# A change to a kernel

A Trainium2 kernel in raw Bass. Each change is traced through the code before it is run; then its result is given, and at the end why.

## The inputs

From the reference program:

~~~python
kernel_name = 'mk_sandwich_d1_jaxref_r2_a8ec8b'
~~~

The reference program's inputs, by name, type and shape:

~~~text
L0_attn_x: float32 [8, 2048, 512]
L0_attn_Wq: float32 [512, 512]
L0_attn_bq: float32 [512]
L0_attn_Wk: float32 [512, 512]
L0_attn_bk: float32 [512]
L0_attn_Wv: float32 [512, 512]
L0_attn_bv: float32 [512]
L0_attn_Wo: float32 [512, 512]
L0_attn_bo: float32 [512]
L0_ffn_attn_mask: bool [2048, 2048]
L0_ffn_Wg: float32 [512, 16]
L0_ffn_Wq: float32 [16, 512, 64]
L0_ffn_bq: float32 [16, 64]
L0_ffn_Wkv: float32 [16, 512, 128]
L0_ffn_bkv: float32 [16, 128]
L0_ffn_Wo: float32 [16, 64, 512]
L0_ffn_bo: float32 [512]
L0_ffn_ln_g: float32 [512]
L0_ffn_ln_b: float32 [512]
~~~

## The kernel

This version passes the check below. Lines that stand in the diff are not repeated here, as marked.

~~~python
from contextlib import ExitStack
import concourse.bass as bass
from concourse import mybir
F32 = mybir.dt.float32
F32R = mybir.dt.float32r
ALU = mybir.AluOpType
ACT = mybir.ActivationFunctionType
AX = mybir.AxisListType
P = 128
B, S, E = 8, 2048, 512
H = 16
D = E // H
EC = E // P
NT = B * S // P
NV = NT // 2
EPS = 1e-5
SCALE = 1.0 / float(D) ** 0.5
OFF = -float(2 ** 100)
DMA = 16
def fused(nc, xa, xr, wq, wk, wv, wo, wq0, wk0, wv0, bo, ln_g, ln_b, v_d, out):
    with ExitStack() as ctx:
        def sb(name, shape, dt=F32):
            return ctx.enter_context(nc.sbuf_tensor(name, shape, dt))
        def sem(name):
            return ctx.enter_context(nc.semaphore(name))
        def bank(name):
            return ctx.enter_context(nc.psum_tensor(name, [P, E], F32))
        wk_hi, wk_lo = sb("wk_hi", [P, EC, E], F32R), sb("wk_lo", [P, EC, E], F32R)
# ... lines 29 to 37 stand in the diff
        g_row = sb("g_row", [P, E])
        b_row = sb("b_row", [P, E])
        minus_half = sb("minus_half", [P, 2])
        x_in = [sb(f"x_in{i}", [P, 2, E]) for i in range(2)]
        xn = [sb(f"xn{i}", [P, E]) for i in range(2)]
        xT_hi = [sb(f"xT_hi{i}", [P, EC, P], F32R) for i in range(2)]
# ... lines 44 to 51 stand in the diff
        pT = [sb(f"pT{i}", [P, 16, 32]) for i in range(2)]
        top = sb("top", [P, 16, 2])
        total = sb("total", [P, 16, 2])
# ... lines 55 to 82 stand in the diff
        aggr_done = {k: sem(f"aggr_done{k}") for k in "XABC"}
        var_done = {k: sem(f"var_done{k}") for k in "XABC"}
        root_done = {k: sem(f"root_done{k}") for k in "XABC"}
        minus_done = {k: sem(f"minus_done{k}") for k in "XABC"}
        shift_done = {k: sem(f"shift_done{k}") for k in "XABC"}
        xn_done = sem("xn_done")
        t_ready = sem("t_ready")
        xhi_done = sem("xhi_done")
        xlo_done = sem("xlo_done")
        k_ready = sem("k_ready")
        q_ready = sem("q_ready")
        v_ready = sem("v_ready")
        s_ready = sem("s_ready")
        o_ready = sem("o_ready")
        y_ready = sem("y_ready")
        kT_done = sem("kT_done")
        qT_done = sem("qT_done")
        vtok_done = sem("vtok_done")
        v_stored = [sem(f"v_stored{i}") for i in range(2)]
        v_moved = [sem(f"v_moved{i}") for i in range(2)]
        k_moved = [sem(f"k_moved{i}") for i in range(2)]
        p_moved = [sem(f"p_moved{i}") for i in range(2)]
        top_done = sem("top_done")
        sub_done = sem("sub_done")
        exp_done = sem("exp_done")
        total_done = sem("total_done")
        inv_done = sem("inv_done")
        norm_done = sem("norm_done")
        pT_done = sem("pT_done")
        ohi_done = sem("ohi_done")
        olo_done = sem("olo_done")
        lny_done = sem("lny_done")
        x1_done = sem("x1_done")
        lnx_done = sem("lnx_done")
        zg_done = sem("zg_done")
        z_done = sem("z_done")
# ... lines 119 to 126 stand in the diff
        def pair(v):
            return 0 <= v < NV
        block = ctx.enter_context(nc.Block())
        @block.sync
        def _(sp):
# ... lines 132 to 158 stand in the diff
                    if t >= 2:
                        sp.wait_ge(o_ready, t - 1)
                    sp.dma_start(v_key[t % 2][:, :, :],
                                 v_d[t % 2].rearrange("(r w) (h d) -> (w h) r d", w=8, d=D)).then_inc(v_moved[t % 2], DMA)
                t = s
                if tile(t):
                    sp.wait_ge(kT_done, t + 1)
# ... lines 166 to 175 stand in the diff
                    sp.wait_ge(pT_done, t + 1)
# ... lines 177 to 186 stand in the diff
                    if 2 <= v < NV:
                        sp.wait_ge(xn_done, 2 * (v - 1))
                        load_x(v)
                else:
                    v = (s - 2) // 2
                    if 2 <= v < NV:
                        sp.wait_ge(x1_done, 2 * (v - 1))
                        load_r(v)
                t = s
                if tile(t):
                    sp.wait_ge(vtok_done, t + 1)
                    if t >= 2:
                        sp.wait_ge(v_moved[t % 2], DMA * (t // 2))
                    sp.dma_start(v_d[t % 2], v_tok[t % 2][:, :]).then_inc(v_stored[t % 2], DMA)
            for i in range(2):
                sp.wait_ge(stored[i], NV // 2 * DMA)
        @block.gpsimd
        def _(pool):
            def root(k, v):
                pool.wait_ge(var_done[k], v + 1)
                nc.gpsimd.tensor_tensor(rs[k][:, v % 2, :], ve[k][:, :], minus_half[:, :], ALU.pow).then_inc(root_done[k], 1)
            for k in "kqv":
                nc.gpsimd.memset(w_0[k][0:1, 0, :], 0.0)
# ... lines 210 to 234 stand in the diff
                    root("A", v)
                t = s - 1
                if tile(t):
                    pool.wait_ge(inv_done, t + 1)
                    nc.gpsimd.tensor_tensor(probs[t % 2][:, :, :, :].rearrange("p i u k -> p (i u) k"),
                                            probs[t % 2][:, :, :, :].rearrange("p i u k -> p (i u) k"),
                                            inv[t % 2][:, :, :].rearrange("p i u -> p (i u)").unsqueeze(2).to_broadcast([P, 32, H]),
                                            ALU.mult).then_inc(norm_done, 1)
                v = (s - 4) // 2
                if s % 2 == 0 and pair(v):
# ... lines 245 to 251 stand in the diff
                    root("B", v)
                    for j in range(2):
                        pool.wait_ge(zg_done, 2 * v + j + 1)
                        nc.gpsimd.tensor_tensor(z[:, j, :], z[:, j, :], b_row[:, :], ALU.add).then_inc(z_done, 1)
                v = (s - 6) // 2
                if s % 2 == 0 and pair(v):
# ... lines 258 to 264 stand in the diff
                    if v >= 2:
                        pool.wait_ge(xn_done, 2 * (v - 1))
                    root("X", v)
        @block.vector
        def _(dve):
            def moments(k, v, scale=1.0, eps=EPS):
                dve.wait_ge(stats_done[k], 2 * (v + 1))
                if v:
                    dve.wait_ge(minus_done[k], v)
                for j in range(2):
                    nc.vector.bn_aggr(mv[k][:, j, :], st[k][:, j, :]).then_inc(aggr_done[k], 1)
                dve.wait_ge(aggr_done[k], 2 * (v + 1))
                if v:
                    dve.wait_ge(root_done[k], v)
                if scale == 1.0:
                    nc.vector.tensor_scalar(ve[k][:, :], mv[k][:, :, 1], eps, None, ALU.add).then_inc(var_done[k], 1)
                else:
# ... lines 282 to 288 stand in the diff
            def even_out(n, k):
                dve.wait_ge(w_loaded[k], 3 * DMA)
                nc.vector.tensor_tensor(raw[k][:, 0, :], raw[k][:, 0, :], w_0[k][:, 0, :], ALU.subtract).then_inc(w_even, 1)
                nc.vector.tensor_tensor(raw[k][:, 1:EC, :], raw[k][:, 1:EC, :],
# ... lines 293 to 353 stand in the diff
                    nc.vector.tensor_reduce(total[:, :, :].rearrange("p i u -> p (i u)"),
                                            probs[t % 2][:, :, :, :].rearrange("p i u k -> p (i u) k"), AX.X, ALU.add
                                            ).then_inc(total_done, 1)
                    dve.wait_ge(total_done, 2 * t + 1)
                    nc.vector.reciprocal(total[:, :, :], total[:, :, :]).then_inc(total_done, 1)
# ... lines 359 to 371 stand in the diff
                    if t >= 2:
                        dve.wait_ge(p_moved[t % 2], 4 * DMA * (t // 2))
                    nc.vector.transpose(pT[t % 2][:, :, :], probs[t % 2][:, :, :, :].rearrange("p i u k -> p i (u k)")
                                        ).then_inc(pT_done, 1)
                v = (s + 4) // 2
                if s % 2 == 0 and 1 <= v < NV:
                    x_moments(v)
                t = s
                if tile(t):
                    dve.wait_ge(q_ready, t + 1)
                    if t >= 2:
                        dve.wait_ge(s_ready, t - 1)
                    nc.vector.transpose(qT[t % 2][:, :, :].rearrange("p n h -> p h n"),
                                        ps_q[:, :].rearrange("p (h d) -> p h d", d=D)).then_inc(qT_done, 1)
                v = (s - 5) // 2
                if s % 2 == 1 and pair(v):
                    for j in range(2):
                        dve.wait_ge(lnx_done, 2 * v + j + 1)
                        nc.vector.tensor_tensor(z[:, j, :], z[:, j, :], g_row[:, :], ALU.mult).then_inc(zg_done, 1)
        @block.scalar
        def _(act):
            def shift(k, v):
                act.wait_ge(aggr_done[k], 2 * (v + 1))
                nc.scalar.activation(nm[k][:, :], mv[k][:, :, 0], ACT.Copy, scale=-1.0).then_inc(minus_done[k], 1)
                act.wait_ge(minus_done[k], v + 1)
                act.wait_ge(root_done[k], v + 1)
                for j in range(2):
                    nc.scalar.activation(sh[k][:, v % 2, j:j + 1], nm[k][:, j:j + 1], ACT.Identity,
                                         scale=rs[k][:, v % 2, j:j + 1]).then_inc(shift_done[k], 1)
            def scaled(dst, src, k, v, j):
                act.wait_ge(shift_done[k], 2 * (v + 1))
                return nc.scalar.activation(dst, src, ACT.Identity, bias=sh[k][:, v % 2, j:j + 1], scale=rs[k][:, v % 2, j:j + 1])
            def normalise(t):
                if t >= 2:
# ... lines 406 to 412 stand in the diff
                if k == "o":
# ... lines 414 to 420 stand in the diff
                    act.wait_ge(t_ready, t + 1)
                    nc.scalar.activation(xT_hi[t % 2][:, :, :], ps_t[:, :].rearrange("p (c n) -> p c n", n=P), ACT.Copy
                                         ).then_inc(xhi_done, 1)
# ... lines 424 to 430 stand in the diff
                    act.wait_ge(sub_done, t + 1)
                    nc.scalar.activation(probs[t % 2][:, :, :, :], probs[t % 2][:, :, :, :], ACT.Exp, scale=SCALE
                                         ).then_inc(exp_done, 1)
                t = s + 2
                if 2 <= t < NT:
                    normalise(t)
# ... lines 437 to 464 stand in the diff
        @block.tensor
        def _(pe):
            def transposes(t):
                pe.wait_ge(xn_done, t + 1)
                if t:
                    pe.wait_ge(xlo_done, t)
                for c in range(EC):
                    mm = nc.tensor.transpose(ps_t[:, c * P:(c + 1) * P], xn[t % 2][:, c * P:(c + 1) * P], ident[:, :])
                mm.then_inc(t_ready, 1)
            def project(t, ps, w_hi, w_lo, ready):
                x_hi, x_lo = xT_hi[t % 2], xT_lo[t % 2]
                for x, w in ((x_hi, w_hi), (x_lo, w_hi), (x_hi, w_lo)):
                    for e in range(EC):
# ... lines 478 to 484 stand in the diff
                    transposes(t)
                t = s - 1
                if tile(t):
                    pe.wait_ge(qT_done, t + 1)
                    pe.wait_ge(k_moved[t % 2], 4 * DMA * (t // 2 + 1))
                    if t:
                        pe.wait_ge(sub_done, t)
# ... lines 492 to 501 stand in the diff
                    pe.wait_ge(v_moved[t % 2], DMA * (t // 2 + 1))
                    pe.wait_ge(p_moved[t % 2], 4 * DMA * (t // 2 + 1))
                    if t:
# ... lines 505 to 547 stand in the diff
    v_d = nc.dram_tensor("v_d", (2, P, E), F32, kind="Internal").ap()
    fused(nc, xa, xr, wq, wk, wv, wo, wq0, wk0, wv0, bo, ln_g, ln_b, v_d, out)
def kernel(**inputs):
    import numpy as np
    from concourse import bacc
    from concourse.bass_utils import run_bass_kernel_spmd
    x = np.asarray(inputs["L0_attn_x"])
    laid = {"xa": x.reshape(B, 8, 2, 4, 2, 4, 4, E).transpose(0, 1, 5, 6, 3, 4, 2, 7).reshape(NV, P, 2, E),
            "xr": x.reshape(B, H, 8, 2, 4, 2, E).transpose(0, 2, 4, 5, 1, 3, 6).reshape(NV, P, 2, E)}
    for n in "qkv":
        w = np.asarray(inputs[f"L0_attn_W{n}"]).T
        laid[f"w{n}0"] = w[0]
        laid[f"w{n}"] = np.concatenate([np.asarray(inputs[f"L0_attn_b{n}"])[None], w[1:]]).reshape(EC, P, E).transpose(1, 0, 2)
    laid["wo"] = np.asarray(inputs["L0_attn_Wo"]).T.reshape(4, EC, D, E).transpose(0, 2, 1, 3).reshape(P, EC, E)
    laid["bo"] = inputs["L0_attn_bo"]
    laid["ln_g"], laid["ln_b"] = inputs["L0_ffn_ln_g"], inputs["L0_ffn_ln_b"]
    order = ["xa", "xr", "wq", "wk", "wv", "wo", "wq0", "wk0", "wv0", "bo", "ln_g", "ln_b"]
    arrays = {f"in_{n}": np.ascontiguousarray(laid[n]) for n in order}
    nc = bacc.Bacc("TRN2", target_bir_lowering=False, num_devices=1)
    args = [nc.dram_tensor(n, a.shape, mybir.dt.from_np(a.dtype), kind="ExternalInput").ap()
            for n, a in arrays.items()]
    out = nc.dram_tensor("out_0", (NV, P, 2, E), F32, kind="ExternalOutput").ap()
    build(nc, *args, out)
    got = run_bass_kernel_spmd(nc, [arrays], core_ids=[0])
    y = got.results[0]["out_0"].reshape(B, 8, 4, 2, H, 2, E)
    return np.ascontiguousarray(y.transpose(0, 4, 1, 5, 2, 3, 6)).reshape(B, S, E)
~~~

## The check

Each version is built for the chip and then run in the instruction-level simulator with its race detector on. The run must end, and the outputs must be finite and agree with the reference within bounds. A version can fail by a data race, a semaphore race, a deadlock, NaN or inf, wrong values, a read of memory that it has not written, or a refusal by the build. The simulator fills memory that was never written with NaN and refuses most reads of bytes that still belong to an earlier tile.

## Change 1, to the kernel above

~~~diff
--- before.py
+++ after.py
@@ -29,9 +29,7 @@
         wq_hi, wq_lo = sb("wq_hi", [P, EC, E], F32R), sb("wq_lo", [P, EC, E], F32R)
         wv_hi, wv_lo = sb("wv_hi", [P, EC, E], F32R), sb("wv_lo", [P, EC, E], F32R)
         wo_hi, wo_lo = sb("wo_hi", [P, EC, E], F32R), sb("wo_lo", [P, EC, E], F32R)
-        bo_raw = sb("bo_raw", [2 * D, E])
-        bo_split = sb("bo_split", [P, E], F32R)
-        ones = sb("ones", [P, P], F32R)
+        bo_row = sb("bo_row", [P, E])
         ident = sb("ident", [P, P])
         block_of = sb("block_of", [P, 4, 2])
         own = sb("own", [P, 2])
@@ -44,8 +42,8 @@
         xT_lo = [sb(f"xT_lo{i}", [P, EC, P], F32R) for i in range(2)]
         kT = [sb(f"kT{i}", [P, 32, H]) for i in range(2)]
         qT = [sb(f"qT{i}", [P, 32, H]) for i in range(2)]
-        k_bd = [sb(f"k_bd{i}", [P, 4, E]) for i in range(2)]
-        p_bd = [sb(f"p_bd{i}", [P, 4, E]) for i in range(2)]
+        k_bd = sb("k_bd", [P, 2, 2, E])
+        p_bd = sb("p_bd", [P, 2, 2, E])
         v_tok = [sb(f"v_tok{i}", [P, E]) for i in range(2)]
         v_key = [sb(f"v_key{i}", [P, 16, D]) for i in range(2)]
         probs = [sb(f"probs{i}", [P, 16, 2, H]) for i in range(2)]
@@ -55,28 +53,30 @@
         inv = [sb(f"inv{i}", [P, 16, 2]) for i in range(2)]
         oT_hi = [sb(f"oT_hi{i}", [P, EC, P], F32R) for i in range(2)]
         oT_lo = [sb(f"oT_lo{i}", [P, EC, P], F32R) for i in range(2)]
-        res = [sb(f"res{i}", [P, 2, E]) for i in range(2)]
-        x1 = [sb(f"x1_{i}", [P, 2, E]) for i in range(2)]
+        res = sb("res", [P, 2, 2, E])
+        x1 = sb("x1", [P, 3, 2, E])
         z = sb("z", [P, 2, E])
-        o_sb = [sb(f"o_sb{i}", [P, 2, E]) for i in range(2)]
+        o_sb = sb("o_sb", [P, 2, 2, E])
         st = {k: sb(f"st{k}", [P, 2, 6]) for k in "XABC"}
         mv = {k: sb(f"mv{k}", [P, 2, 2]) for k in "XABC"}
         ve = {k: sb(f"ve{k}", [P, 2]) for k in "XABC"}
         rs = {k: sb(f"rs{k}", [P, 2, 2]) for k in "XABC"}
         nm = {k: sb(f"nm{k}", [P, 2]) for k in "XABC"}
         sh = {k: sb(f"sh{k}", [P, 2, 2]) for k in "XABC"}
-        ps_t, ps_k, ps_q, ps_v = bank("ps_t"), bank("ps_k"), bank("ps_q"), bank("ps_v")
-        ps_s, ps_o = bank("ps_s"), bank("ps_o")
-        ps_y = [bank(f"ps_y{i}") for i in range(2)]
+        ps_t, ps_kv, ps_q, ps_y = bank("ps_t"), bank("ps_kv"), bank("ps_q"), bank("ps_y")
+        ps_s = ctx.enter_context(nc.psum_tensor("ps_s", [P, 2, E], F32))
+        ps_o = ctx.enter_context(nc.psum_tensor("ps_o", [P, 2, E], F32))
         w_loaded = {k: sem(f"w{k}_loaded") for k in "kqvo"}
         w0_loaded = sem("w0_loaded")
         w_even = sem("w_even")
         w_cast = sem("w_cast")
         w_split = sem("w_split")
-        bd_zeroed = sem("bd_zeroed")
+        k_zeroed = sem("k_zeroed")
+        p_zeroed = sem("p_zeroed")
         b_loaded = sem("b_loaded")
         consts = sem("consts")
-        bo_done = sem("bo_done")
+        own_done = sem("own_done")
+        y_done = sem("y_done")
         x_loaded = [sem(f"x_loaded{i}") for i in range(2)]
         r_loaded = [sem(f"r_loaded{i}") for i in range(2)]
         stats_done = {k: sem(f"stats_done{k}") for k in "XABC"}
@@ -119,8 +119,9 @@
         lnz_done = sem("lnz_done")
         out_done = sem("out_done")
         stored = [sem(f"stored{i}") for i in range(2)]
-        raw = {"k": k_bd[0], "q": k_bd[1], "v": p_bd[0], "o": p_bd[1]}
-        w_0 = {"k": z, "q": o_sb[0], "v": o_sb[1]}
+        raw = {"k": x1[:, 0:2, :, :].rearrange("p a b e -> p (a b) e"), "q": res[:, :, :, :].rearrange("p a b e -> p (a b) e"),
+               "v": o_sb[:, :, :, :].rearrange("p a b e -> p (a b) e"), "o": k_bd[:, :, :, :].rearrange("p a b e -> p (a b) e")}
+        w_0 = {"k": z[:, :, :], "q": p_bd[:, 0, :, :], "v": p_bd[:, 1, :, :]}
         slots = range(-4, NT + 8)
         def tile(t):
             return 0 <= t < NT
@@ -132,27 +133,28 @@
             def load_x(v):
                 sp.dma_start(x_in[v % 2][:, :, :], xa[v]).then_inc(x_loaded[v % 2], DMA)
             def load_r(v):
-                sp.dma_start(res[v % 2][:, :, :], xr[v]).then_inc(r_loaded[v % 2], DMA)
-            load_x(0)
+                sp.dma_start(res[:, v % 2, :, :], xr[v]).then_inc(r_loaded[v % 2], DMA)
+            for j in range(2):
+                sp.dma_start(x_in[0][:, j, :], xa[0][:, j, :]).then_inc(x_loaded[0], DMA)
             sp.wait_ge(consts, 1)
             for k, w, w0 in (("k", wk, wk0), ("q", wq, wq0), ("v", wv, wv0)):
-                sp.dma_start(raw[k][:, :, :], w).then_inc(w_loaded[k], DMA)
+                sp.dma_start(raw[k], w).then_inc(w_loaded[k], DMA)
                 row = w0.rearrange("(a f) -> a f", a=1)
                 sp.dma_start(w_0[k][1:P, 0, :], row.broadcast_to([P - 1, E])).then_inc(w_loaded[k], DMA)
                 sp.dma_start(w_0[k][:, 1, :], row.broadcast_to([P, E])).then_inc(w_loaded[k], DMA)
-            sp.dma_start(raw["o"][:, :, :], wo).then_inc(w_loaded["o"], DMA)
             load_x(1)
-            for row in (0, D):
-                sp.dma_start(bo_raw[row:row + 1, :], bo.rearrange("(a f) -> a f", a=1)).then_inc(b_loaded, DMA)
+            sp.dma_start(raw["o"], wo).then_inc(w_loaded["o"], DMA)
+            sp.dma_start(bo_row[:, :], bo.rearrange("(a f) -> a f", a=1).broadcast_to([P, E])).then_inc(b_loaded, DMA)
             sp.dma_start(g_row[:, :], ln_g.rearrange("(a f) -> a f", a=1).broadcast_to([P, E])).then_inc(b_loaded, DMA)
             sp.dma_start(b_row[:, :], ln_b.rearrange("(a f) -> a f", a=1).broadcast_to([P, E])).then_inc(b_loaded, DMA)
+            sp.wait_ge(w_split, 2)
             load_r(0)
             load_r(1)
             for s in slots:
                 v = (s - 7) // 2
                 if s % 2 == 1 and pair(v):
                     sp.wait_ge(out_done, 2 * (v + 1))
-                    sp.dma_start(out[v], o_sb[v % 2][:, :, :]).then_inc(stored[v % 2], DMA)
+                    sp.dma_start(out[v], o_sb[:, v % 2, :, :]).then_inc(stored[v % 2], DMA)
                 t = s - 1
                 if tile(t):
                     sp.wait_ge(v_stored[t % 2], DMA * (t // 2 + 1))
@@ -166,10 +168,10 @@
                     if t >= 2:
                         sp.wait_ge(s_ready, t - 1)
                     else:
-                        sp.wait_ge(bd_zeroed, t + 1)
+                        sp.wait_ge(k_zeroed, 1)
                     for g in range(4):
                         rows = slice(32 * g, 32 * g + 32)
-                        sp.dma_start(k_bd[t % 2][rows, g, :], kT[t % 2][rows, :, :].rearrange("p n h -> p (n h)")
+                        sp.dma_start(k_bd[rows, t % 2, g % 2, :], kT[t % 2][rows, :, :].rearrange("p n h -> p (n h)")
                                      ).then_inc(k_moved[t % 2], DMA)
                 t = s - 1
                 if tile(t):
@@ -177,10 +179,10 @@
                     if t >= 2:
                         sp.wait_ge(o_ready, t - 1)
                     else:
-                        sp.wait_ge(bd_zeroed, t + 3)
+                        sp.wait_ge(p_zeroed, 1)
                     for c in range(4):
                         rows = slice(32 * c, 32 * c + 32)
-                        sp.dma_start(p_bd[t % 2][rows, c, :], pT[t % 2][rows, :, :].rearrange("p n h -> p (n h)")
+                        sp.dma_start(p_bd[rows, t % 2, c % 2, :], pT[t % 2][rows, :, :].rearrange("p n h -> p (n h)")
                                      ).then_inc(p_moved[t % 2], DMA)
                 if s % 2 == 1:
                     v = (s + 1) // 2 + 2
@@ -210,25 +212,24 @@
             nc.gpsimd.drain().then_inc(consts, 1)
             nc.gpsimd.memset(minus_half[:, :], -0.5).then_inc(consts, 1)
             nc.gpsimd.memset(ident[:, :], 0.0).then_inc(consts, 1)
-            nc.gpsimd.memset(ones[:, :].bitcast(F32), 1.0).then_inc(consts, 1)
-            nc.gpsimd.memset(bo_split[:, :].bitcast(F32), 0.0).then_inc(consts, 1)
             nc.gpsimd.memset(block_of[:, :, :], 1.0).then_inc(consts, 1)
             for i in range(2):
                 nc.gpsimd.memset(xn[i][:, 0:1], 1.0).then_inc(consts, 1)
-            pool.wait_ge(consts, 8)
+            pool.wait_ge(consts, 6)
             nc.gpsimd.affine_select(out=ident[:, :], in_=ident[:, :], compare_op=ALU.not_equal, fill=1.0,
                                     base=0, pattern=[[-1, P]], channel_multiplier=1).then_inc(consts, 1)
-            pool.wait_ge(consts, 9)
+            pool.wait_ge(consts, 7)
             nc.gpsimd.affine_select(out=block_of[:, :, :], in_=block_of[:, :, :], compare_op=ALU.is_ge, fill=0.0,
                                     base=0, pattern=[[-32, 4], [-H, 2]], channel_multiplier=1).then_inc(consts, 1)
-            pool.wait_ge(consts, 10)
+            pool.wait_ge(consts, 8)
             nc.gpsimd.affine_select(out=block_of[:, :, :], in_=block_of[:, :, :], compare_op=ALU.is_ge, fill=0.0,
                                     base=H - 1, pattern=[[32, 4], [H, 2]], channel_multiplier=-1).then_inc(consts, 1)
             root("X", 0)
-            for i, buf in enumerate((k_bd[0], k_bd[1], p_bd[0], p_bd[1])):
-                pool.wait_ge(w_split, i + 1)
-                nc.gpsimd.memset(buf[:, :, :], 0.0).then_inc(bd_zeroed, 1)
-            pool.wait_ge(b_loaded, 4 * DMA)
+            pool.wait_ge(w_even, 6)
+            nc.gpsimd.memset(p_bd[:, :, :, :], 0.0).then_inc(p_zeroed, 1)
+            pool.wait_ge(w_split, 4)
+            nc.gpsimd.memset(k_bd[:, :, :, :], 0.0).then_inc(k_zeroed, 1)
+            pool.wait_ge(b_loaded, 3 * DMA)
             for s in slots:
                 v = (s - 4) // 2
                 if s % 2 == 0 and pair(v):
@@ -245,7 +246,7 @@
                     pool.wait_ge(r_loaded[v % 2], DMA * (v // 2 + 1))
                     for j in range(2):
                         pool.wait_ge(lny_done, 2 * v + j + 1)
-                        nc.gpsimd.tensor_tensor(x1[v % 2][:, j, :], x1[v % 2][:, j, :], res[v % 2][:, j, :], ALU.add
+                        nc.gpsimd.tensor_tensor(x1[:, v % 3, j, :], x1[:, v % 3, j, :], res[:, v % 2, j, :], ALU.add
                                                 ).then_inc(x1_done, 1)
                 v = (s - 5) // 2
                 if s % 2 == 1 and pair(v):
@@ -258,7 +259,7 @@
                     root("C", v)
                     for j in range(2):
                         pool.wait_ge(lnz_done, 2 * v + j + 1)
-                        nc.gpsimd.tensor_tensor(o_sb[v % 2][:, j, :], o_sb[v % 2][:, j, :], x1[v % 2][:, j, :], ALU.add
+                        nc.gpsimd.tensor_tensor(o_sb[:, v % 2, j, :], o_sb[:, v % 2, j, :], x1[:, v % 3, j, :], ALU.add
                                                 ).then_inc(out_done, 1)
                 v = (s + 4) // 2
                 if s % 2 == 0 and 1 <= v < NV:
@@ -282,7 +283,7 @@
                     nc.vector.tensor_scalar(ve[k][:, :], mv[k][:, :, 1], scale, eps, ALU.mult, ALU.add
                                             ).then_inc(var_done[k], 1)
             def x_moments(v):
-                dve.wait_ge(x_loaded[v % 2], DMA * (v // 2 + 1))
+                dve.wait_ge(x_loaded[v % 2], DMA * (v // 2 + 1 + (v % 2 == 0)))
                 for j in range(2):
                     nc.vector.bn_stats(st["X"][:, j, :], x_in[v % 2][:, j, :]).then_inc(stats_done["X"], 1)
                 moments("X", v)
@@ -293,61 +294,72 @@
                                         w_0[k][:, 1, :].unsqueeze(1).to_broadcast([P, EC - 1, E]), ALU.subtract).then_inc(w_even, 1)
             def low(n, k, hi, lo):
                 dve.wait_ge(w_cast, n + 1)
-                nc.vector.tensor_tensor(lo[:, :, :], raw[k][:, :, :], hi[:, :, :].bitcast(F32), ALU.subtract).then_inc(w_split, 1)
+                nc.vector.tensor_tensor(lo[:, :, :], raw[k], hi[:, :, :].bitcast(F32), ALU.subtract).then_inc(w_split, 1)
+            def x_low(t):
+                dve.wait_ge(xhi_done, t + 1)
+                nc.vector.tensor_tensor(xT_lo[t % 2][:, :, :], ps_t[:, :].rearrange("p (c n) -> p c n", n=P),
+                                        xT_hi[t % 2][:, :, :].bitcast(F32), ALU.subtract).then_inc(xlo_done, 1)
             x_moments(0)
             even_out(0, "k")
             even_out(1, "q")
             low(0, "k", wk_hi, wk_lo)
+            x_low(0)
             even_out(2, "v")
             low(1, "q", wq_hi, wq_lo)
             low(2, "v", wv_hi, wv_lo)
             low(3, "o", wo_hi, wo_lo)
-            dve.wait_ge(consts, 11)
-            nc.vector.tensor_reduce(own[:, :], block_of[:, :, :].rearrange("p c u -> p u c"), AX.X, ALU.add).then_inc(bo_done, 1)
-            dve.wait_ge(b_loaded, 4 * DMA)
-            for row in (0, D):
-                nc.vector.tensor_copy(bo_split[row:row + 1, :], bo_raw[row:row + 1, :]).then_inc(bo_done, 1)
-            dve.wait_ge(bo_done, 3)
-            nc.vector.tensor_tensor(bo_split[D:D + 1, :], bo_raw[D:D + 1, :], bo_split[D:D + 1, :].bitcast(F32), ALU.subtract
-                                    ).then_inc(bo_done, 1)
+            dve.wait_ge(consts, 9)
+            nc.vector.tensor_reduce(own[:, :], block_of[:, :, :].rearrange("p c u -> p u c"), AX.X, ALU.add).then_inc(own_done, 1)
+            dve.wait_ge(b_loaded, 3 * DMA)
+            dve.wait_ge(own_done, 1)
             for s in slots:
                 t = s - 3
                 if tile(t):
+                    v = t // 2
                     dve.wait_ge(y_ready, t + 1)
-                    nc.vector.bn_stats(st["A"][:, t % 2, :], ps_y[t % 2][:, :]).then_inc(stats_done["A"], 1)
+                    if v >= 3:
+                        dve.wait_ge(out_done, 2 * (v - 3) + t % 2 + 1)
+                    nc.vector.tensor_tensor(x1[:, v % 3, t % 2, :], ps_y[:, :], bo_row[:, :], ALU.add).then_inc(y_done, 1)
+                t = s + 1
+                if 1 <= t < NT:
+                    x_low(t)
+                t = s - 3
+                if tile(t):
+                    v = t // 2
+                    dve.wait_ge(y_done, t + 1)
+                    nc.vector.bn_stats(st["A"][:, t % 2, :], x1[:, v % 3, t % 2, :]).then_inc(stats_done["A"], 1)
                     if t % 2 == 1:
-                        moments("A", t // 2)
-                t = s + 1
-                if tile(t):
-                    dve.wait_ge(xhi_done, t + 1)
-                    nc.vector.tensor_tensor(xT_lo[t % 2][:, :, :], ps_t[:, :].rearrange("p (c n) -> p c n", n=P),
-                                            xT_hi[t % 2][:, :, :].bitcast(F32), ALU.subtract).then_inc(xlo_done, 1)
-                t = s - 1
-                if tile(t):
-                    scores = ps_s[:, :].rearrange("p (i k) -> p i k", k=H)
+                        moments("A", v)
+                t = s - 1
+                if tile(t):
+                    scores = ps_s[:, :, 0:E // 2].rearrange("p r (i k) -> p r i k", k=H)
+                    tops = top[:, :, :].rearrange("p (r i) u -> p r (i u)", r=2)
                     dve.wait_ge(s_ready, t + 1)
-                    nc.vector.tensor_reduce(top[:, :, :].rearrange("p i u -> p (i u)"), scores, AX.X, ALU.max).then_inc(top_done, 1)
+                    nc.vector.tensor_reduce(tops, scores, AX.X, ALU.max).then_inc(top_done, 1)
                     dve.wait_ge(top_done, t + 1)
-                    nc.vector.tensor_tensor(probs[t % 2][:, :, :, :].rearrange("p i u k -> p (i u) k"), scores,
-                                            top[:, :, :].rearrange("p i u -> p (i u)").unsqueeze(2).to_broadcast([P, 32, H]),
-                                            ALU.subtract).then_inc(sub_done, 1)
+                    nc.vector.tensor_tensor(probs[t % 2][:, :, :, :].rearrange("p (r i) u k -> p r (i u) k", r=2), scores,
+                                            tops.unsqueeze(3).to_broadcast([P, 2, 16, H]), ALU.subtract).then_inc(sub_done, 1)
                 t = s - 2
                 if tile(t):
                     dve.wait_ge(ohi_done, t + 1)
-                    nc.vector.tensor_tensor(oT_lo[t % 2][:, :, :], ps_o[:, :].rearrange("p (c n) -> p c n", n=P),
-                                            oT_hi[t % 2][:, :, :].bitcast(F32), ALU.subtract).then_inc(olo_done, 1)
-                v = (s - 5) // 2
-                if s % 2 == 1 and pair(v):
-                    for j in range(2):
+                    nc.vector.tensor_tensor(oT_lo[t % 2][:, :, :].rearrange("p a (r n) -> p r a n", r=2),
+                                            ps_o[:, :, 0:E // 2].rearrange("p r (a n) -> p r a n", a=EC),
+                                            oT_hi[t % 2][:, :, :].rearrange("p a (r n) -> p r a n", r=2).bitcast(F32),
+                                            ALU.subtract).then_inc(olo_done, 1)
+                def middle_stats(j):
+                    v = (s - 5) // 2
+                    if s % 2 == 1 and pair(v):
                         dve.wait_ge(x1_done, 2 * v + j + 1)
-                        nc.vector.bn_stats(st["B"][:, j, :], x1[v % 2][:, j, :]).then_inc(stats_done["B"], 1)
-                    moments("B", v, 1.0 + EPS, EPS * EPS)
-                v = (s - 6) // 2
-                if s % 2 == 0 and pair(v):
-                    for j in range(2):
+                        nc.vector.bn_stats(st["B"][:, j, :], x1[:, v % 3, j, :]).then_inc(stats_done["B"], 1)
+                        if j == 1:
+                            moments("B", v, 1.0 + EPS, EPS * EPS)
+                    v = (s - 6) // 2
+                    if s % 2 == 0 and pair(v):
                         dve.wait_ge(z_done, 2 * v + j + 1)
                         nc.vector.bn_stats(st["C"][:, j, :], z[:, j, :]).then_inc(stats_done["C"], 1)
-                    moments("C", v)
+                        if j == 1:
+                            moments("C", v)
+                middle_stats(0)
                 t = s - 1
                 if tile(t):
                     dve.wait_ge(exp_done, t + 1)
@@ -359,13 +371,14 @@
                     dve.wait_ge(total_done, 2 * t + 2)
                     nc.vector.tensor_tensor(inv[t % 2][:, :, :], total[:, :, :], own[:, :].unsqueeze(1).to_broadcast([P, 16, 2]),
                                             ALU.mult).then_inc(inv_done, 1)
+                middle_stats(1)
                 t = s
                 if tile(t):
                     dve.wait_ge(k_ready, t + 1)
                     if t >= 2:
                         dve.wait_ge(k_moved[t % 2], 4 * DMA * (t // 2))
                     nc.vector.transpose(kT[t % 2][:, :, :].rearrange("p n h -> p h n"),
-                                        ps_k[:, :].rearrange("p (h d) -> p h d", d=D)).then_inc(kT_done, 1)
+                                        ps_kv[:, :].rearrange("p (h d) -> p h d", d=D)).then_inc(kT_done, 1)
                 t = s - 1
                 if tile(t):
                     dve.wait_ge(norm_done, t + 1)
@@ -406,7 +419,7 @@
                     act.wait_ge(t_ready, t - 1)
                 scaled(xn[t % 2][:, 1:E], x_in[t // 2 % 2][:, t % 2, 1:E], "X", t // 2, t % 2).then_inc(xn_done, 1)
             shift("X", 0)
-            act.wait_ge(consts, 8)
+            act.wait_ge(consts, 6)
             normalise(0)
             normalise(1)
             for n, (k, hi) in enumerate((("k", wk_hi), ("q", wq_hi), ("v", wv_hi), ("o", wo_hi))):
@@ -414,7 +427,7 @@
                     act.wait_ge(w_loaded[k], DMA)
                 else:
                     act.wait_ge(w_even, 2 * (n + 1))
-                nc.scalar.activation(hi[:, :, :], raw[k][:, :, :], ACT.Copy).then_inc(w_cast, 1)
+                nc.scalar.activation(hi[:, :, :], raw[k], ACT.Copy).then_inc(w_cast, 1)
             for s in slots:
                 t = s + 1
                 if tile(t):
@@ -424,7 +437,8 @@
                 t = s - 2
                 if tile(t):
                     act.wait_ge(o_ready, t + 1)
-                    nc.scalar.activation(oT_hi[t % 2][:, :, :], ps_o[:, :].rearrange("p (c n) -> p c n", n=P), ACT.Copy
+                    nc.scalar.activation(oT_hi[t % 2][:, :, :].rearrange("p a (r n) -> p r a n", r=2),
+                                         ps_o[:, :, 0:E // 2].rearrange("p r (a n) -> p r a n", a=EC), ACT.Copy
                                          ).then_inc(ohi_done, 1)
                 t = s - 1
                 if tile(t):
@@ -437,28 +451,26 @@
                 v = (s - 4) // 2
                 if s % 2 == 0 and pair(v):
                     shift("A", v)
-                    if v >= 2:
-                        act.wait_ge(out_done, 2 * (v - 1))
-                    for j in range(2):
-                        scaled(x1[v % 2][:, j, :], ps_y[j][:, :], "A", v, j).then_inc(lny_done, 1)
+                    for j in range(2):
+                        scaled(x1[:, v % 3, j, :], x1[:, v % 3, j, :], "A", v, j).then_inc(lny_done, 1)
                 v = (s - 5) // 2
                 if s % 2 == 1 and pair(v):
                     shift("B", v)
                     for j in range(2):
-                        scaled(z[:, j, :], x1[v % 2][:, j, :], "B", v, j).then_inc(lnx_done, 1)
+                        scaled(z[:, j, :], x1[:, v % 3, j, :], "B", v, j).then_inc(lnx_done, 1)
                 v = (s - 6) // 2
                 if s % 2 == 0 and pair(v):
                     shift("C", v)
                     if v >= 2:
                         act.wait_ge(stored[v % 2], DMA * (v // 2))
                     for j in range(2):
-                        scaled(o_sb[v % 2][:, j, :], z[:, j, :], "C", v, j).then_inc(lnz_done, 1)
+                        scaled(o_sb[:, v % 2, j, :], z[:, j, :], "C", v, j).then_inc(lnz_done, 1)
                 t = s
                 if tile(t):
                     act.wait_ge(v_ready, t + 1)
                     if t >= 2:
                         act.wait_ge(v_stored[t % 2], DMA * (t // 2))
-                    nc.scalar.activation(v_tok[t % 2][:, :], ps_v[:, :], ACT.Copy).then_inc(vtok_done, 1)
+                    nc.scalar.activation(v_tok[t % 2][:, :], ps_kv[:, :], ACT.Copy).then_inc(vtok_done, 1)
                 v = (s + 4) // 2
                 if s % 2 == 0 and 1 <= v < NV:
                     shift("X", v)
@@ -478,7 +490,7 @@
                         mm = nc.tensor.matmul(ps[:, :], x[:, e, :], w[:, e, :], start=x is x_hi and w is w_hi and e == 0,
                                               stop=w is w_lo and e == EC - 1)
                 mm.then_inc(ready, 1)
-            pe.wait_ge(consts, 11)
+            pe.wait_ge(consts, 9)
             for s in slots:
                 t = s + 1
                 if tile(t):
@@ -492,10 +504,12 @@
                     for a in range(4):
                         for c in range(4):
                             n = 8 * a + 2 * c
-                            mm = nc.tensor.matmul(ps_s[32 * c:32 * c + 32, a * P:(a + 1) * P],
-                                                  qT[t % 2][:, n:n + 2, :].rearrange("p n h -> p (n h)"),
-                                                  k_bd[t % 2][:, :, n * H:n * H + 32], start=True, stop=True,
-                                                  tile_position=(0, 32 * c), skip_group_check=True)
+                            for r in range(2):
+                                half = slice(64 * r, 64 * r + 64)
+                                mm = nc.tensor.matmul(ps_s[32 * c:32 * c + 32, r, a * 64:a * 64 + 64],
+                                                      qT[t % 2][half, n:n + 2, :].rearrange("p n h -> p (n h)"),
+                                                      k_bd[half, t % 2, :, n * H:n * H + 32], start=True, stop=True,
+                                                      tile_position=(64 * r, 32 * c), skip_group_check=True)
                     mm.then_inc(s_ready, 1)
                 t = s - 2
                 if tile(t):
@@ -505,43 +519,41 @@
                         pe.wait_ge(olo_done, t)
                     for a in range(4):
                         for g in range(4):
-                            n = 4 * a + g
-                            mm = nc.tensor.matmul(ps_o[32 * g:32 * g + 32, a * P:(a + 1) * P],
-                                                  v_key[t % 2][:, 4 * g + a, :], p_bd[t % 2][:, :, 32 * n:32 * n + 32],
-                                                  start=True, stop=True, tile_position=(0, 32 * g), skip_group_check=True)
+                            n = 8 * (g // 2) + 2 * a + g % 2
+                            for r in range(2):
+                                half = slice(64 * r, 64 * r + 64)
+                                mm = nc.tensor.matmul(ps_o[32 * g:32 * g + 32, r, a * 64:a * 64 + 64],
+                                                      v_key[t % 2][half, 4 * g + a, :], p_bd[half, t % 2, :, 32 * n:32 * n + 32],
+                                                      start=True, stop=True, tile_position=(64 * r, 32 * g), skip_group_check=True)
                     mm.then_inc(o_ready, 1)
                 t = s
                 if tile(t):
                     pe.wait_ge(xlo_done, t + 1)
                     if t:
-                        pe.wait_ge(kT_done, t)
+                        pe.wait_ge(vtok_done, t)
                     else:
                         pe.wait_ge(w_split, 1)
-                    project(t, ps_k, wk_hi, wk_lo, k_ready)
+                    project(t, ps_kv, wk_hi, wk_lo, k_ready)
                     if t:
                         pe.wait_ge(qT_done, t)
                     else:
                         pe.wait_ge(w_split, 2)
                     project(t, ps_q, wq_hi, wq_lo, q_ready)
+                    pe.wait_ge(kT_done, t + 1)
+                    if t == 0:
+                        pe.wait_ge(w_split, 3)
+                    project(t, ps_kv, wv_hi, wv_lo, v_ready)
+                t = s - 2
+                if tile(t):
+                    pe.wait_ge(olo_done, t + 1)
                     if t:
-                        pe.wait_ge(vtok_done, t)
+                        pe.wait_ge(y_done, t)
                     else:
-                        pe.wait_ge(w_split, 3)
-                    project(t, ps_v, wv_hi, wv_lo, v_ready)
-                t = s - 2
-                if tile(t):
-                    pe.wait_ge(olo_done, t + 1)
-                    if t >= 2:
-                        pe.wait_ge(lny_done, t - 1)
-                    else:
-                        pe.wait_ge(bo_done, 4)
                         pe.wait_ge(w_split, 4)
-                    ps = ps_y[t % 2]
-                    nc.tensor.matmul(ps[:, :], ones[:, :], bo_split[:, :], start=True, stop=False)
                     o_hi, o_lo = oT_hi[t % 2], oT_lo[t % 2]
                     for o, w in ((o_hi, wo_hi), (o_lo, wo_hi), (o_hi, wo_lo)):
                         for a in range(EC):
-                            mm = nc.tensor.matmul(ps[:, :], o[:, a, :], w[:, a, :], start=False,
+                            mm = nc.tensor.matmul(ps_y[:, :], o[:, a, :], w[:, a, :], start=o is o_hi and w is wo_hi and a == 0,
                                                   stop=w is wo_lo and a == EC - 1)
                     mm.then_inc(y_ready, 1)
 def build(nc, xa, xr, wq, wk, wv, wo, wq0, wk0, wv0, bo, ln_g, ln_b, out):
~~~

### Trace

1. The hunks, in order.
- Constants: `bo_raw`, `bo_split` and `ones` go; `bo_row` [P, E] comes.
- Buffers: `k_bd`, `p_bd`, `res` and `o_sb` become single [P, 2, 2, E] tensors; `x1` becomes [P, 3, 2, E].
- PSUM: `ps_k`/`ps_v` merge into `ps_kv`, `ps_y` becomes one bank, `ps_s` and `ps_o` become [P, 2, E].
- Semaphores: `k_zeroed`, `p_zeroed`, `own_done`, `y_done` replace `bd_zeroed`, `bo_done`.
- Aliases: `raw` sits on x1, res, o_sb, k_bd; `w_0` on z and p_bd.
- SP: x pair 0 in two DMAs, `load_r` behind `w_split` 2, half-indexed moves into k_bd/p_bd.
- Pool: consts thresholds drop by two; two zeroing memsets; x1 indexed v % 3.
- DVE: `x_low(0)` enters the prologue, the bias add writes x1, `middle_stats` is split.
- ACT: new views, in-place normalisation of x1.
- PE: scores and output as 64-row halves, shared `ps_kv`, one `ps_y`.

2. PSUM space: ps_t, ps_kv, ps_q, ps_y are four banks of 2 KiB; ps_s and ps_o are [P, 2, 512] fp32, two banks each. The total is 8 banks, 16 KiB per partition, exactly what exists. SBUF shrinks in several places (bo_raw, bo_split and ones go) and grows by one x1 pair of 4 KiB and bo_row of 2 KiB; k_bd and p_bd halve, each from 16 KiB to 8 KiB. No shortage follows.

3. Pool constants: do the new thresholds match? Increments are the drain (1), minus_half (2), ident (3), block_of (4) and two xn memsets (5, 6). `pool.wait_ge(consts, 6)` matches, then the three affine selects give 7, 8, 9. ACT waits 6 and PE and DVE wait 9, so the counts agree.

4. x pair 0: two DMAs put 32 on `x_loaded[0]`. `DMA * (v // 2 + 1 + (v % 2 == 0))` gives 32 at v=0, 16 at v=1, 48 at v=2. Pair 2 adds 16 to 32, making 48. This closes on the arithmetic; full increments are awaited, which is what the Trainium skill's DMA page requires for all data to have landed.

5. Aliases: p_bd holds the first rows for q and v. Its memset waits `w_even` 6, that is, all six even_out instructions, each later than the loads by `dve.wait_ge(w_loaded[k], 3 * DMA)`. k_bd holds raw o and is zeroed behind `w_split` 4, whose last increment follows `w_cast` 4. res is reloaded behind `w_split` 2, which covers q. Overwriting early is excluded there.

6. The DVE prologue now runs: x_moments(0), even_out(0), even_out(1), low(0), `x_low(0)`, even_out(2), low(1), low(2), low(3). Its new element opens with `dve.wait_ge(xhi_done, t + 1)`, so `xhi_done >= 1`. Who supplies that? The only increment is in ACT's slot loop: `nc.scalar.activation(xT_hi[t % 2]...).then_inc(xhi_done, 1)` under `t = s + 1`, first reached at s = -1.

7. What does ACT do before its slot loop? In order: `shift("X", 0)`, `act.wait_ge(consts, 6)`, `normalise(0)`, `normalise(1)`, then four casts of raw weights. For k, q and v the wait is `act.wait_ge(w_even, 2 * (n + 1))`: 2, 4, 6. For o it is w_loaded. Only then comes `for s in slots:`.

8. Values by hand. even_out makes two increments of w_even. After even_out(0) and even_out(1), w_even = 4. ACT's k cast passes (2), giving w_cast = 1; the q cast passes (4), giving w_cast = 2. DVE's low(0) waits w_cast 1 and makes w_split = 1. DVE then reaches x_low(0), with xhi_done = 0. ACT reaches the v cast, which wants w_even = 6. The fifth and sixth increments come from even_out(2, "v"), which sits after x_low(0) in DVE's own stream.

9. Could either wait be satisfied another way? w_even is incremented only in even_out, and all three calls are DVE's. xhi_done is incremented only by ACT inside the slots. The stretch of ACT code from `normalise(1)` to the first slot is printed in full and has no earlier xT_hi write. PE can reach `transposes(0)` once xn_done is 1 and consts is 9, and raise t_ready to 1, but that feeds only ACT instructions standing behind the blocked v cast. The Trainium skill's PSUM page states that ScalarE and VectorE queues are strict FIFO, so even_out(2) cannot overtake x_low(0), nor the xT_hi activation the v cast.

10. The circle is therefore: DVE `xhi_done >= 1` → ACT slot s = -1 → ACT v cast `w_even >= 6` → DVE even_out(2) → behind DVE `xhi_done >= 1`. It does not depend on timing. Before the change the same xT_lo subtraction stood in the slot loop, after every even_out.

11. Other engines at that point: Pool is held at `pool.wait_ge(w_even, 6)`, SP at `sp.wait_ge(w_split, 2)` with w_split = 1, and PE can at most finish transposes(0) and then needs xlo_done. None of them increments w_even or xhi_done, so nothing breaks the circle.

12. Could an earlier fault show first? Scores use `qT[half]` and `k_bd[half, ...]` at rows 64·r with `tile_position=(64 * r, 32 * c)`, and write `ps_s[32c.., r, ...]`: the row start matches the operands, the column matches the output, and the two row tiles go to different banks, as the PSUM page's warning about row tiles asks. x_low takes one PSUM and one SBUF input, the bias add likewise, so the one-PSUM-input rule holds. The score subtraction has broadcast SBUF tops beside PSUM scores, also legal.

13. The remaining sharing: `ps_kv` gets k after `vtok_done` t and v after `kT_done` t+1. `ps_y` is reused behind `y_done`. x1 slot v % 3 is rewritten after `out_done` of v - 3. Those orders hold, but they lie beyond the stop.

14. Weighing: the only fault met is the circle in steps 6 to 10, certain on every schedule and in the prologue, before any output is stored. No race or uninitialised read appears among the loads, moments, first even_outs and normalisations that run ahead of it. The forecast is a deadlock with DVE on xhi_done and ACT on w_even.

Verdict before the run: it deadlocks (chance of passing: 3 in 100).

### Result

The version deadlocked.

~~~text
DeadlockException: Deadlock detected!
simulate(): machine quiescent with 25 timeline(s) still parked — deadlock:
  core 0 I-10793: parked on SemWait { wait: SyncWait { sync_type: semaphore, id: 105, ant_name: Some("w_even"), wait_mode: sem_ge_imm, wait_value: Some(6), wait_reg: None }, receive_overhead_ns: 8 }
  core 0 I-14694: parked on SemWait { wait: SyncWait { sync_type: semaphore, id: 145, ant_name: Some("xlo_done"), wait_mode: sem_ge_imm, wait_value: Some(1), wait_reg: None }, receive_overhead_ns: 29 }
  core 0 I-2772: parked on SemWait { wait: SyncWait { sync_type: semaphore, id: 105, ant_name: Some("w_even"), wait_mode: sem_ge_imm, wait_value: Some(6), wait_reg: None }, receive_overhead_ns: 35 }
[cut]
~~~

## Trying a fix

Step 10 found this circle: two parked waits are `w_even` 6, another is PE's `xlo_done` 1; the cut hides DVE's `xhi_done`. `x_low(0)` set it off. Moving it behind `even_out(2, "v")` is too early, since ACT's `shift("X", 1)` precedes `xhi_done`; the slot loop must supply it.

~~~diff
--- before.py
+++ after.py
@@ -304,5 +304,4 @@
             even_out(1, "q")
             low(0, "k", wk_hi, wk_lo)
-            x_low(0)
             even_out(2, "v")
             low(1, "q", wq_hi, wq_lo)
@@ -322,5 +321,5 @@
                     nc.vector.tensor_tensor(x1[:, v % 3, t % 2, :], ps_y[:, :], bo_row[:, :], ALU.add).then_inc(y_done, 1)
                 t = s + 1
-                if 1 <= t < NT:
+                if tile(t):
                     x_low(t)
                 t = s - 3
~~~

DVE now raises `w_even` to 6 and finishes all splits unaided. At s = -2 it supplies the X moments for pair 1 that ACT's `shift("X", 1)` awaits; at s = -1 ACT raises `xhi_done`, and `x_low(0)` follows. Tile 0 is still split once, so counts and space stay. The remaining risk is a hidden fault in the shared `ps_kv`, the 64-row halves or the aliases; their printed waits close, so success is likely. Chance of passing: 88 in 100.

The patched version passed the check.

The run confirms that the circle is gone; a chip run was not made. The patch cures the fault but gives up the early split of tile 0. "must supply it" is too strong: ACT could write `xT_hi` for tile 0 after `normalise(1)`, before the casts, with its loop starting at tile 1. "finishes all splits unaided" is false: `low` waits for ACT's `w_cast`. Neither hunk was tested alone.

## Why change 1 failed

The deciding rule comes from the code together with the Trainium skill's PSUM page: both queues are strict FIFO, so an increment queued behind a blocked wait cannot arrive. A chip would hang as well, because the circle does not depend on timing (not run).

The trace in hindsight. The forecast was right, and by the real cause. Steps 8 and 9 decided it and hold. The trace did not mention a second circle over the same line: at s = -2, before the first `xhi_done`, ACT's `shift("X", 1)` wants `aggr_done["X"]` at 4, which DVE supplies only in its own slot loop. A reordering inside the DVE prologue alone would therefore still have stopped. The later checks in steps 12 and 13, on row tiles, `ps_kv`, `ps_y` and the three `x1` slots, could not be tested by the stopped run. The patched version leaves those lines alone and passes in the simulator, which settles nothing about a chip.

To carry over. When a waiting instruction moves earlier in its engine's stream, for example from a loop into a prologue, find where its producer's engine issues the matching increment. Then check that no wait ahead of that increment, in the prologue or in earlier loop slots, needs, directly or through another engine, something queued behind the moved instruction.
